# A change to a kernel

A Trainium2 kernel in Tile for eight cores. Each change is traced through the code before it is run; then its result is given, and at the end why.

## The inputs

From the reference program:

~~~python
kernel_name = 'mk_hybrid_d1_jaxref_r8_314518'
~~~

The reference program's inputs, by name, type and shape, before any split over the cores:

~~~text
L0_attn_a_x: bfloat16 [1, 2048, 128]
L0_attn_a_W_K: bfloat16 [16, 64, 128]
L0_attn_a_W_Q: bfloat16 [16, 64, 128]
L0_attn_a_W_V: bfloat16 [16, 64, 128]
L0_attn_a_W_O: bfloat16 [128, 1024]
L0_attn_b_w_qkv: bfloat16 [384, 128]
L0_attn_b_b_qkv: bfloat16 [384]
L0_attn_b_w_out: bfloat16 [128, 128]
L0_attn_b_b_out: bfloat16 [128]
L0_ffn_w_red: bfloat16 [128, 16]
L0_ffn_wg: bfloat16 [8, 16]
L0_ffn_w1: bfloat16 [8, 128, 512]
L0_ffn_b1: bfloat16 [8, 512]
L0_ffn_w2: bfloat16 [8, 512, 128]
L0_ffn_b2: bfloat16 [8, 128]
~~~

## The kernel

This version passes the check below. Parts that the changes do not touch are left out, as marked.

~~~python
from contextlib import ExitStack
import concourse.bass as bass
from concourse import mybir
from concourse.kernels.custom_comms.mesh import (
    tile_mesh_allgather_device,
    tile_mesh_alltoall_device,
)
F32 = mybir.dt.float32
BF = mybir.dt.bfloat16
U32 = mybir.dt.uint32
AF = mybir.ActivationFunctionType
ALU = mybir.AluOpType
AX = mybir.AxisListType
CORES = ("core_a", "core_b", "hbm")
GROUPS = [list(range(8))]
# ... lines 16 to 24 left out
H = mybir.dt.float16
I32 = mybir.dt.int32
ET = mybir.EngineType
S4_SAFE = (75.0 / 16.0) ** 4
def _build(ctx, tc, ins, outs):
# ... lines 30 to 32 left out
    sb = ctx.enter_context(tc.tile_pool(name="sb", bufs=1))
    wk = ctx.enter_context(tc.tile_pool(name="wk", bufs=3))
    psS = ctx.enter_context(tc.tile_pool(name="psS", bufs=2, space=bass.MemoryType.PSUM))
    psZ = ctx.enter_context(tc.tile_pool(name="psZ", bufs=1, space=bass.MemoryType.PSUM))
    psM = ctx.enter_context(tc.tile_pool(name="psM", bufs=1, space=bass.MemoryType.PSUM))
    psD = ctx.enter_context(tc.tile_pool(name="psD", bufs=1, space=bass.MemoryType.PSUM))
    def s_tile(nm, dt=F32):
        return psS.tile([128, 2, 512 if dt == F32 else 1024], dt, tag="s", name=nm)
    def z_tile(nm):
        return psZ.tile([128, 2, 512], F32, tag="z", name=nm)
    def m_tile(nm, dt=F32):
        return psM.tile([128, 512 if dt == F32 else 1024], dt, tag="m", name=nm)
    def d_tile(nm, dt=F32):
        return psD.tile([128, 512 if dt == F32 else 1024], dt, tag="d", name=nm)
    mm = nc.tensor.matmul
    tr = nc.tensor.transpose
    V = nc.vector
    stt = nc.vector.scalar_tensor_tensor
    nc.scalar.preload_act_table_set("natural_log_exp_and_others")
    xs = sb.tile([128, 16, 128], BF, name="xs")
    xv = x[0, :, :].rearrange("(j b p) d -> j p b d", j=4, p=128)
    wqkv_a = sb.tile([128, 3, 128], BF, name="wqkv_a")
    load = nc.sync.dma_start
    load(out=xs[:, 0:4, :], in_=xv[0])
    for i, nm in enumerate(("L0_attn_a_W_Q", "L0_attn_a_W_K", "L0_attn_a_W_V")):
        load(out=wqkv_a[:, i, :], in_=ins[nm].rearrange("h e d -> (h e) d"))
    for j in range(1, 4):
        load(out=xs[:, 4 * j : 4 * j + 4, :], in_=xv[j])
    wo = sb.tile([128, 8, 128], BF, name="wo")
    load(out=wo[:], in_=ins["L0_attn_a_W_O"].rearrange("m (c f) -> m c f", c=8))
    wred = sb.tile([128, 16], BF, name="wred")
    load(out=wred[:], in_=ins["L0_ffn_w_red"][:, :])
    wg = sb.tile([8, 16], BF, name="wg")
    load(out=wg[:], in_=ins["L0_ffn_wg"][:, :])
    w1r = sb.tile([128, 8, 512], BF, name="w1r")
    w1b = sb.tile([128, 8, 512], BF, name="w1b")
    w2 = sb.tile([128, 8, 4, 128], BF, name="w2")
    w1d, w2d = ins["L0_ffn_w1"], ins["L0_ffn_w2"]
    load(out=w1r[0:1, :, :], in_=ins["L0_ffn_b1"][:, :].unsqueeze(0))
    for hf in range(2):
        es = slice(4 * hf, 4 * hf + 4)
        load(out=w1r[1:128, es, :], in_=w1d[es, 1:128, :].rearrange("e d f -> d e f"))
        load(out=w1b[1:128, es, :], in_=w1d[es, 0, :].partition_broadcast(127))
    pid_sp = nc.sync.partition_id()
    xo = sb.tile([128, 2, 128], BF, name="xo")
    for j in range(4):
        load(out=xo[64 * (j % 2) : 64 * (j % 2) + 64, j // 2, :],
             in_=x[0, bass.ds(pid_sp * 64 + 512 * j, 64), :])
    for e in range(8):
        load(out=w2[:, e], in_=w2d[e].rearrange("(k p) d -> p k d", p=128))
    b2r = sb.tile([128, 1024], BF, name="b2r")
    wl = sb.tile([128, 3, 128], BF, name="wl")
    load(out=wl[:], in_=ins["L0_attn_b_w_qkv"].rearrange("(c o) d -> o c d", c=3))
    bl = sb.tile([128, 3], BF, name="bl")
    load(out=bl[:], in_=ins["L0_attn_b_b_qkv"].rearrange("(c o) -> o c", c=3))
    wob = sb.tile([128, 128], BF, name="wob")
# ... lines 89 to 105 stand in the diff
    e8 = sb.tile([128, 8], F32, name="e8")
    V.memset(e8[:], 2.718281828459045)
    onesf = sb.tile([128, 128], F32, name="onesf")
    V.memset(onesf[:], 1.0)
    caus = sb.tile([128, 2, 128], BF, name="caus")
    V.memset(caus[:], 1.0)
    nc.gpsimd.affine_select(out=caus[:], in_=caus[:], compare_op=ALU.is_ge, fill=0.0, base=0,
# ... lines 113 to 184 stand in the diff
        V.tensor_scalar(out=cneg[:], in0=pcm[:, 0:128], scalar1=-1.0, scalar2=1e30, op0=ALU.add, op1=ALU.mult)
        for j in range(4):
            zn = wk.tile([128, 4, 2, 64], H, tag="zn", bufs=2, name=f"szn{j}")
            for q4 in range(4):
                qb = 4 * j + q4
                for h in range(2):
                    hr_ = slice(64 * h, 64 * h + 64)
                    S = wk.tile([128, 2048], F32, tag="sS", bufs=1, name=f"sS{qb}_{h}")
                    for kc in range(0, qb + 1, 4):
                        w = 128 * min(4, qb + 1 - kc)
                        ps = m_tile(f"sps{qb}_{h}_{kc}")
                        mm(ps[:, 0:w], QT[hr_, 128 * qb : 128 * qb + 128], KT[hr_, 128 * kc : 128 * kc + w],
                           start=True, stop=True)
                        V.tensor_copy(S[:, 128 * kc : 128 * kc + w], ps[:, 0:w])
                    n = 128 * (qb + 1)
                    V.tensor_add(S[:, n - 128 : n], S[:, n - 128 : n], cneg[:])
                    mxs = wk.tile([128, 3], F32, tag="mxs", name=f"smx{qb}_{h}")
                    V.tensor_reduce(out=mxs[:, 0:1], in_=S[:, 0:n], axis=AX.X, op=ALU.max)
                    V.tensor_scalar(out=mxs[:, 1:2], in0=mxs[:, 0:1], scalar1=-0.125, scalar2=None, op0=ALU.mult)
                    P = wk.tile([128, 2048], BF, tag="sP", bufs=1, name=f"sP{qb}_{h}")
                    nc.scalar.activation(P[:, 0:n], S[:, 0:n], AF.Exp, scale=0.125, bias=mxs[:, 1:2],
                                         accum_out=mxs[:, 2:3])
                    zz = d_tile(f"szz{qb}_{h}")
                    for kb in range(qb + 1):
                        pp = m_tile(f"spp{qb}_{h}_{kb}", BF)
                        tr(pp[:, 0:128], P[:, 128 * kb : 128 * kb + 128], idb[:])
                        PT = wk.tile([128, 128], BF, tag="sPT", bufs=2, name=f"sPT{qb}_{h}_{kb}")
                        V.tensor_copy(PT[:], pp[:, 0:128])
                        mm(zz[:, 0:64], PT[:], VV[:, kb, h, 0:64], start=(kb == 0), stop=(kb == qb))
                    V.reciprocal(mxs[:, 0:1], mxs[:, 2:3])
                    V.tensor_scalar(out=zn[:, q4, h, :], in0=zz[:, 0:64], scalar1=mxs[:, 0:1], scalar2=None,
                                    op0=ALU.mult)
            pz = m_tile(f"spz{j}", H)
# ... lines 218 to 299 stand in the diff
        nc.gpsimd.affine_select(out=c64[64 * g : 64 * g + 64, :], in_=c64[64 * g : 64 * g + 64, :],
                                compare_op=ALU.is_ge, fill=0.0, base=0,
                                pattern=[[1, 64]], channel_multiplier=-1)
    hm = sb.tile([128, 16], F32, name="hm")
    nc.gpsimd.memset(hm[:], 1.0)
    nc.gpsimd.affine_select(out=hm[:], in_=hm[:], compare_op=ALU.is_ge, fill=0.0, base=0,
                            pattern=[[-8, 16]], channel_multiplier=1)
    nc.gpsimd.affine_select(out=hm[:], in_=hm[:], compare_op=ALU.is_ge, fill=0.0, base=7,
                            pattern=[[8, 16]], channel_multiplier=-1)
    hr = sb.tile([128, 4], F32, name="hr")
    V.tensor_reduce(out=hr[:], in_=hm[:].rearrange("p (g i) -> p i g", i=4), axis=AX.X, op=ALU.add)
    row0 = sb.tile([128, 128], BF, name="row0")
    nc.gpsimd.memset(row0[:], 0.0)
    nc.gpsimd.memset(row0[0:1, :], 1.0)
    iota8 = sb.tile([128, 8], F32, name="iota8")
    nc.gpsimd.iota(iota8[:], pattern=[[1, 8]], base=0, channel_multiplier=0, allow_small_or_imprecise_dtypes=True)
    nc.gpsimd.memset(w1b[0:1, :, :], 0.0)
    W1 = sb.tile([128, 8, 512], H, name="W1")
    for e in range(8):
        nc.gpsimd.tensor_tensor(out=W1[:, e, :], in0=w1r[:, e, :], in1=w1b[:, e, :], op=ALU.subtract)
    nc.gpsimd.memset(b2r[:], 0.0)
    load(out=b2r[0:1, :], in_=ins["L0_ffn_b2"].rearrange("e d -> (e d)").unsqueeze(0))
    xnt = {}
    for nm in ("m1b0", "lb0", "m2b0", "m1b1", "lb1", "m2b1"):
        xnt[nm] = sb.tile([128, 128], F32, name="xn_" + nm)
        nc.gpsimd.memset(xnt[nm][:, 0:1], 1.0)
    va2 = []
    for b in range(2):
        va = sb.tile([128, 2, 16, 9], H, name=f"va{b}")
        nc.gpsimd.memset(va[:], 0.0)
        for g in range(2):
            nc.gpsimd.memset(va[64 * g : 64 * g + 64, g, :, 8:9], 1.0)
        va2.append(va)
    before = sb.tile([128, 8, 8], F32, name="before")
# ... lines 334 to 340 stand in the diff
    nc.gpsimd.memset(Wm[:, :, 8:9, 0:1], 1.0)
    for g in range(2):
        V.tensor_copy(Wm[:, g, 0:8, g], before[:, bass.ds(pid_dve, 1), :].rearrange("p o c -> p (o c)"))
# ... lines 344 to 393 stand in the diff
        for j in (2 * b, 2 * b + 1):
            p0 = 64 * (j % 2)
# ... lines 396 to 401 stand in the diff
    def norm(src, nm, mk):
        xn = xnt[nm[-4:] if nm[-4:] in xnt else nm[-3:]]
        st = wk.tile([128, 6], F32, tag="st1", name=pfx + nm + "st")
        ag = wk.tile([128, 4], F32, tag="ag1", name=pfx + nm + "ag")
# ... lines 406 to 418 stand in the diff
        copy(xf[:], t[:, 0:128])
        lg = t[:, 128:136]
        mm(lg, xf[:], G[:], start=True, stop=True, skip_group_check=True)
        mx = wk.tile([128, 8], F32, tag="mx", name=pfx + nm + "mx")
        ix = wk.tile([128, 8], U32, tag="ix", name=pfx + nm + "ix")
        u = wk.tile([128, 8], F32, tag="u", name=pfx + nm + "u")
        eu = wk.tile([128, 8], F32, tag="eu", name=pfx + nm + "eu")
# ... lines 426 to 437 stand in the diff
        return oh, g
    def accumulate(acc, y, g, e, nm, dst):
        if dst is None:
            na = wk.tile([128, 128], F32, tag="acc" + nm[-2:], name=f"{nm}acc{e}")
            dst = na[:]
# ... lines 443 to 450 stand in the diff
            for i in range(4):
                e = 4 * hf + i
                mm(bc[:, 128 * i : 128 * i + 128], oh[:, e : e + 1].to_broadcast([128, 128]), idh[:],
# ... lines 454 to 466 stand in the diff
            mm(y[:], row0[:], b2r[:, 512 * eg : 512 * eg + 512], start=True, stop=False, skip_group_check=True)
# ... lines 468 to 479 stand in the diff
               skip_group_check=True)
        hps = []
        for pr in range(4):
            hp = s_tile(f"{nm}h{pr}")
            for i in range(2):
                for f in range(4):
                    mm(hp[:, i, 128 * f : 128 * f + 128], W1[:, 2 * pr + i, 128 * f : 128 * f + 128], xb[:],
# ... lines 487 to 493 stand in the diff
            nc.scalar.activation(hs[:], hps[pr][:], AF.Gelu)
            for i in range(2):
                e = 2 * pr + i
                y = zt[:, e // 4, 128 * (e % 4) : 128 * (e % 4) + 128]
                for f in range(4):
                    mm(y, hs[:, i, 128 * f : 128 * f + 128], w2[:, e, f, :], start=False, stop=(f == 3),
                       skip_group_check=True)
                acc = accumulate(acc, y, g, e, nm, dst if e == 7 else None)
# ... lines 502 to 508 stand in the diff
        mm(t[:, 256:512], xb[:], wlT[:, 1:3, :].rearrange("p a b -> p (a b)"), start=True, stop=True,
           skip_group_check=True)
        for c in range(2):
            mm(t[:, 128 * c : 128 * c + 128], wlT[:, c, :], xb[:], start=True, stop=True, skip_group_check=True)
        E = sb.tile([128, 384], F32, name=pfx + nm + "E")
# ... lines 514 to 519 stand in the diff
            V.tensor_copy(va[64 * g : 64 * g + 64, g, :, 0:8],
                          t[64 * g : 64 * g + 64, 384:512].rearrange("p (h e) -> p h e", h=16))
# ... lines 522 to 527 stand in the diff
        st = sb.tile([128, 2, 9], F32, name=pfx + nm + "st_")
        V.tensor_mul(stm[:], pst[:, 0:288].rearrange("p (g h e) -> p g h e", g=2, h=16),
                     hm[:].unsqueeze(1).unsqueeze(3).to_broadcast([128, 2, 16, 9]))
# ... lines 531 to 541 stand in the diff
                    ts = slice(64 * par, 64 * par + 64)
                    mm(view[64 * par : 64 * par + 64, k, 0:256], qkT[gs, 1, ts], Qx[gs, :, ts],
                       start=True, stop=True, skip_group_check=True, tile_position=(32 * rg, 64 * par))
            n = len(rgs)
# ... lines 546 to 556 stand in the diff
                     Wm[:].rearrange("p a c g -> p a (c g)").unsqueeze(3).to_broadcast([128, 2, 18, 9]))
        pre = sb.tile([128, 2, 9], F32, name=pfx + nm + "pre")
        V.tensor_reduce(out=pre[:], in_=sw[:].rearrange("p a c e -> p a e c"), axis=AX.X, op=ALU.add)
        Sx = sb.tile([128, 2, 16, 9], BF, name=pfx + nm + "Sx")
        V.tensor_mul(Sx[:], pre[:].unsqueeze(2).to_broadcast([128, 2, 16, 9]),
                     hm[:].unsqueeze(1).unsqueeze(3).to_broadcast([128, 2, 16, 9]))
# ... lines 563 to 568 stand in the diff
        pcv = pc[:, 0:144].rearrange("p (h e) -> p h e", e=9)
        V.tensor_scalar_add(den[:], pcv[:, :, 8], 1e-6)
# ... lines 571 to 580 stand in the diff
        V.tensor_add(x3[:], pob[:, 0:128], x2b[:])
        return x3[:]
    def scores_d(nm):
        for rg in range(4):
            t = d_tile(f"{nm}pS{rg}")
            yield (rg,), t[:].unsqueeze(1)
    def scores_s(nm):
        for pr in range(2):
            t = s_tile(f"{nm}pS{pr}")
            yield (2 * pr, 2 * pr + 1), t
    def s1_tile(nm, dt=F32):
        return s_tile(nm, dt)[:, 0, :]
    def finish(b, x4):
        fin = sb.tile([128, 8, 128], BF, name=pfx + f"fin{b}")
        tile_mesh_allgather_device(tc, fin[:], x4, "R p f -> S p R f", replica_groups=GROUPS, stream=pfx + f"fin{b}")
        ov = out[0, 1024 * b : 1024 * b + 1024, :].rearrange("(g c t) d -> g t c d", g=2, c=8)
        for g in range(2):
            (nc.sync if g == 0 else nc.scalar).dma_start(out=ov[g], in_=fin[64 * g : 64 * g + 64])
    def carry():
# ... lines 600 to 617 stand in the diff
        send2 = [sb.tile([128, 512], H, name=f"slow_send{j}") for j in range(4)]
        slow_attention(send2)
        recv.clear()
# ... lines 621 to 629 stand in the diff
~~~

## The check

Each version is built for the chip and then run in the instruction-level simulator with its race detector on. The run must end, and the outputs must be finite and agree with the reference within bounds. A version can fail by a data race, a semaphore race, a deadlock, NaN or inf, wrong values, a read of memory that it has not written, or a refusal by the build. The simulator fills memory that was never written with NaN and refuses most reads of bytes that still belong to an earlier tile. Tile gives a tile its slot at its first write; tiles of one tag take their slots in the order in which the code first writes them, while other ready work may be reordered; a deadlock over slots is found when the kernel is built.

## Change 1, to the kernel above

~~~diff
--- before.py
+++ after.py
@@ -89,17 +89,16 @@
     load(out=wob[:], in_=ins["L0_attn_b_w_out"][:, :])
     bob = sb.tile([128, 128], BF, name="bob")
     load(out=bob[:], in_=ins["L0_attn_b_b_out"][:].partition_broadcast(128))
+    pid_dve = nc.vector.partition_id()
     idf = sb.tile([128, 128], F32, name="idf")
     V.memset(idf[:], 0.0)
     nc.gpsimd.affine_select(out=idf[:], in_=idf[:], compare_op=ALU.not_equal, fill=1.0, base=0,
                             pattern=[[-1, 128]], channel_multiplier=1)
     idb = sb.tile([128, 128], BF, name="idb")
     idh = sb.tile([128, 128], H, name="idh")
-    V.tensor_copy(idh[:], idf[:])
-    V.tensor_copy(idb[:], idf[:])
     epsc = sb.tile([128, 1], F32, name="epsc")
     V.memset(epsc[:], 1e-5)
-    mhalf = sb.tile([128, 4], F32, name="mhalf")
+    mhalf = sb.tile([128, 8], F32, name="mhalf")
     V.memset(mhalf[:], -0.5)
     neg1 = sb.tile([128, 1], F32, name="neg1")
     V.memset(neg1[:], -1.0)
@@ -113,72 +112,75 @@
                             pattern=[[0, 2], [1, 128]], channel_multiplier=-1)
     VV = sb.tile([128, 16, 2, 65], H, name="VV")
     nc.gpsimd.memset(VV[:, :, :, 64:65], 1.0)
-    pw = m_tile("pw", BF)
-    for i in range(3):
-        tr(pw[:, 128 * i : 128 * i + 128], wqkv_a[:, i, :], idb[:])
     wT = sb.tile([128, 3, 128], BF, name="wT")
-    V.tensor_copy(wT[:].rearrange("p a b -> p (a b)"), pw[:, 0:384])
     xT = sb.tile([128, 2048], H, name="xT")
     QT = sb.tile([128, 2048], H, name="QT")
     KT = sb.tile([128, 2048], H, name="KT")
-    def prep(j, fast, apply_eng, t_x, t_k, t_q, t_v):
-        b0 = 4 * j
-        st = wk.tile([128, 4, 6], F32, tag="st4", name=f"st{j}")
+    def prep_stats(js):
+        n = 4 * len(js)
+        nm = "".join(map(str, js))
+        st = wk.tile([128, n, 6], F32, tag=f"st{n}", name=f"st{nm}_{len(recv)}")
+        s = wk.tile([128, 4, n], F32, tag=f"lns{n}", name=f"lns{nm}_{len(recv)}")
+        r = wk.tile([128, 2, n], F32, tag=f"lnr{n}", name=f"lnr{nm}_{len(recv)}")
+        d, v = s[:, 0, :], s[:, 1, :]
+        def bn(k):
+            V.bn_stats(out=st[:, k, :], in_=xs[:, 4 * js[0] + k, :])
+        def small(fast):
+            V.tensor_sub(d, st[:, :, 1], st[:, :, 4])
+            V.tensor_add(v, st[:, :, 2], st[:, :, 5])
+            V.tensor_add(s[:, 3, :], st[:, :, 1], st[:, :, 4])
+            stt(out=d, in0=d, scalar=32.0, in1=d, op0=ALU.mult, op1=ALU.mult)
+            V.tensor_add(v, v, d)
+            if fast:
+                nc.scalar.activation(s[:, 2, :], v, AF.Ln, scale=1.0 / 128, bias=epsc[:])
+                nc.scalar.activation(r[:, 0, :], s[:, 2, :], AF.Exp, scale=-0.5)
+            else:
+                V.tensor_scalar(out=s[:, 2, :], in0=v, scalar1=1.0 / 128, scalar2=1e-5, op0=ALU.mult, op1=ALU.add)
+                nc.gpsimd.tensor_tensor(out=r[:, 0, :], in0=s[:, 2, :], in1=mhalf[:, 0:n], op=ALU.pow)
+        def nmr():
+            stt(out=r[:, 1, :], in0=s[:, 3, :], scalar=-0.5, in1=r[:, 0, :], op0=ALU.mult, op1=ALU.mult)
+        return r, bn, small, nmr
+    def prep_apply(j, r, k0, engs):
+        xn = wk.tile([128, 4, 128], H, tag="xn", name=f"xn{j}_{len(recv)}")
         for b in range(4):
-            V.bn_stats(out=st[:, b, :], in_=xs[:, b0 + b, :])
-        s = wk.tile([128, 4, 4], F32, tag="lns4", name=f"lns{j}")
-        d, v = s[:, 0, :], s[:, 1, :]
-        V.tensor_sub(d, st[:, :, 1], st[:, :, 4])
-        V.tensor_add(v, st[:, :, 2], st[:, :, 5])
-        V.tensor_add(s[:, 3, :], st[:, :, 1], st[:, :, 4])
-        stt(out=d, in0=d, scalar=32.0, in1=d, op0=ALU.mult, op1=ALU.mult)
-        V.tensor_add(v, v, d)
-        r = wk.tile([128, 2, 4], F32, tag="lnr4", name=f"lnr{j}")
-        if fast:
-            nc.scalar.activation(s[:, 2, :], v, AF.Ln, scale=1.0 / 128, bias=epsc[:])
-            nc.scalar.activation(r[:, 0, :], s[:, 2, :], AF.Exp, scale=-0.5)
-        else:
-            V.tensor_scalar(out=s[:, 2, :], in0=v, scalar1=1.0 / 128, scalar2=1e-5, op0=ALU.mult, op1=ALU.add)
-            nc.gpsimd.tensor_tensor(out=r[:, 0, :], in0=s[:, 2, :], in1=mhalf[:], op=ALU.pow)
-        stt(out=r[:, 1, :], in0=s[:, 3, :], scalar=-0.5, in1=r[:, 0, :], op0=ALU.mult, op1=ALU.mult)
-        xn = wk.tile([128, 4, 128], H, tag="xn", name=f"xn{j}")
-        for b in range(4):
-            apply_eng.tensor_scalar(out=xn[:, b, :], in0=xs[:, b0 + b, :], scalar1=r[:, 0, b : b + 1],
-                                    scalar2=r[:, 1, b : b + 1], op0=ALU.mult, op1=ALU.add)
-        pt = t_x(f"pt{j}", H)
+            if engs[b] is nc.scalar:
+                nc.scalar.activation(xn[:, b, :], xs[:, 4 * j + b, :], AF.Identity, scale=r[:, 0, k0 + b : k0 + b + 1],
+                                     bias=r[:, 1, k0 + b : k0 + b + 1])
+            else:
+                engs[b].tensor_scalar(out=xn[:, b, :], in0=xs[:, 4 * j + b, :], scalar1=r[:, 0, k0 + b : k0 + b + 1],
+                                      scalar2=r[:, 1, k0 + b : k0 + b + 1], op0=ALU.mult, op1=ALU.add)
+        return xn
+    def prep_xT(j, xn, mk):
+        pt = mk(f"pt{j}_{len(recv)}", H)
         for b in range(4):
             tr(pt[:, 128 * b : 128 * b + 128], xn[:, b, :], idh[:])
+        V.tensor_copy(xT[:, 512 * j : 512 * j + 512], pt[:, 0:512])
+    def prep_qk(j, i, dst, pq, copies):
         cs = slice(512 * j, 512 * j + 512)
-        V.tensor_copy(xT[:, cs], pt[:, 0:512])
-        pq = t_q(f"pq{j}")
-        mm(pq[:], wT[:, 0, :], xT[:, cs], start=True, stop=True)
-        if fast:
-            nc.scalar.copy(QT[:, cs], pq[:])
-        else:
-            V.tensor_copy(QT[:, cs], pq[:])
-        pk = t_k(f"pk{j}")
-        mm(pk[:], wT[:, 1, :], xT[:, cs], start=True, stop=True)
-        V.tensor_copy(KT[:, cs], pk[:])
-        pv = t_v(f"pv{j}")
+        mm(pq, wT[:, i, :], xT[:, cs], start=True, stop=True)
+        for eng, lo, hi in copies:
+            (eng.copy if eng is nc.scalar else eng.tensor_copy)(dst[:, 512 * j + lo : 512 * j + hi], pq[:, lo:hi])
+    def prep_v(j, mk):
+        pv = mk(f"pv{j}_{len(recv)}")
         for b in range(4):
             mm(pv[:, 128 * b : 128 * b + 128], xT[:, 512 * j + 128 * b : 512 * j + 128 * b + 128], wT[:, 2, :],
                start=True, stop=True, skip_group_check=True)
-        V.tensor_copy(VV[:, b0 : b0 + 4, :, 0:64], pv[:].rearrange("p (b h e) -> p b h e", b=4, h=2))
-    def halves(mk, nm):
-        cell = {}
-        def get(i):
-            def f(_nm, _dt=F32):
-                if "t" not in cell:
-                    cell["t"] = mk(nm)
-                return cell["t"][:, i, :]
-            return f
-        return get(0), get(1)
-    sA = halves(s_tile, "pqk0")
-    prep(0, True, V, m_tile, sA[0], sA[1], d_tile)
+        V.tensor_copy(VV[:, 4 * j : 4 * j + 4, :, 0:64], pv[:].rearrange("p (b h e) -> p b h e", b=4, h=2))
+    def prep(j, mk):
+        r, bn, small, nmr = prep_stats((j,))
+        for k in range(4):
+            bn(k)
+        small(True)
+        nmr()
+        prep_xT(j, prep_apply(j, r, 0, [V] * 4), mk)
+        prep_qk(j, 0, QT, mk(f"spq{j}")[:], [(V, 0, 512)])
+        prep_qk(j, 1, KT, mk(f"spk{j}")[:], [(V, 0, 512)])
+        prep_v(j, mk)
+    recv = []
     send = [sb.tile([128, 512], H, name=f"send{j}") for j in range(4)]
     def slow_attention(send2):
         for j in range(4):
-            prep(j, True, V, m_tile, m_tile, m_tile, m_tile)
+            prep(j, m_tile)
         pcm = m_tile("pcm", BF)
         tr(pcm[:, 0:128], caus[:, 0, :], idb[:])
         cneg = sb.tile([128, 128], F32, name="cneg")
@@ -218,82 +220,100 @@
             for q4 in range(4):
                 tr(pz[:, 128 * q4 : 128 * q4 + 128], zn[:, q4].rearrange("p h e -> p (h e)"), idh[:])
             V.tensor_copy(send2[j][:], pz[:, 0:512])
-    recv = []
     def exchange(j, src, stream):
         rv = sb.tile([128, 8, 64], H, name="recv" + stream)
         tile_mesh_alltoall_device(tc, rv[:], src[:].rearrange("p (s t) -> p s t", s=8),
                                   replica_groups=GROUPS, stream=stream)
         recv.append(rv)
-    def attend(j):
-        nkb = 4 * j + 4
-        z = z_tile(f"z{j}")
-        first = [True, True]
-        pend = []
-        def pv_step(kb, P):
-            c0 = max(0, kb - 4 * j)
-            for h in range(2):
-                for qb in range(c0, 4):
-                    mm(z[:, h, 65 * qb : 65 * qb + 65], P[:, h, 128 * (qb - c0) : 128 * (qb - c0) + 128],
-                       VV[:, kb, h, :], start=first[h], stop=(kb == 4 * j + qb), skip_group_check=True)
-                    first[h] = False
-        for kb in range(nkb):
-            c0 = max(0, kb - 4 * j)
-            w = 512 - 128 * c0
-            S = s_tile(f"S{j}_{kb}")
-            ks = slice(128 * kb, 128 * kb + 128)
-            qs = slice(512 * j + 128 * c0, 512 * j + 512)
-            for h in range(2):
-                mm(S[:, h, 0:w], KT[64 * h : 64 * h + 64, ks], QT[64 * h : 64 * h + 64, qs], start=True, stop=True)
-            P = wk.tile([128, 2, 512], BF, tag="P", bufs=4, name=f"P{j}_{kb}")
-            nc.scalar.activation(P[:, :, 0:w], S[:, :, 0:w], AF.Exp, scale=0.125)
-            if kb >= 4 * j:
-                V.tensor_mul(P[:, :, 0:128], P[:, :, 0:128], caus[:])
-            pend.append((kb, P))
-            if len(pend) > 1:
-                pv_step(*pend.pop(0))
-        pv_step(*pend.pop(0))
-        zv = z[:, :, 0:260].rearrange("p h (q e) -> p h q e", q=4)
+    units = [(j, kb) for j in range(4) for kb in range(4 * j + 4)]
+    Ss, Ps, zs, norms = {}, {}, {}, []
+    def score(i):
+        j, kb = units[i]
+        c0 = max(0, kb - 4 * j)
+        w = 512 - 128 * c0
+        S = Ss[i] = s_tile(f"S{i}")
+        for h in range(2):
+            mm(S[:, h, 0:w], KT[64 * h : 64 * h + 64, 128 * kb : 128 * kb + 128],
+               QT[64 * h : 64 * h + 64, 512 * j + 128 * c0 : 512 * j + 512], start=True, stop=True)
+    def soft(i):
+        j, kb = units[i]
+        c0 = max(0, kb - 4 * j)
+        w = 512 - 128 * c0
+        P = Ps[i] = wk.tile([128, 2, 512], BF, tag="P", bufs=5, name=f"P{i}")
+        nc.scalar.activation(P[:, :, 0:w], Ss.pop(i)[:, :, 0:w], AF.Exp, scale=0.125)
+        if kb >= 4 * j:
+            V.tensor_mul(P[:, :, 0:128], P[:, :, 0:128], caus[:])
+    def values(i):
+        j, kb = units[i]
+        c0 = max(0, kb - 4 * j)
+        if kb == 0:
+            zs[j] = z_tile(f"z{j}")
+        z, P = zs[j], Ps.pop(i)
+        for h in range(2):
+            for qb in range(c0, 4):
+                mm(z[:, h, 65 * qb : 65 * qb + 65], P[:, h, 128 * (qb - c0) : 128 * (qb - c0) + 128],
+                   VV[:, kb, h, :], start=(kb == 0 and qb == 0), stop=(kb == 4 * j + qb), skip_group_check=True)
+        if kb == 4 * j + 3:
+            norms.append(normalise(j))
+    def normalise(j):
+        zv = zs[j][:, :, 0:260].rearrange("p h (q e) -> p h q e", q=4)
         rl = wk.tile([128, 2, 4], F32, tag="rl", name=f"rl{j}")
         V.reciprocal(rl[:], zv[:, :, :, 64])
         zn = wk.tile([128, 4, 2, 64], H, tag="zn", bufs=2, name=f"zn{j}")
         for h in range(2):
             V.tensor_mul(zn[:, :, h, :], zv[:, h, :, 0:64],
                          rl[:, h, :].unsqueeze(2).to_broadcast([128, 4, 64]))
+        yield
         pz = m_tile(f"pz{j}", H)
         for qb in range(4):
             tr(pz[:, 128 * qb : 128 * qb + 128], zn[:, qb].rearrange("p h e -> p (h e)"), idh[:])
         V.tensor_copy(send[j][:], pz[:, 0:512])
         exchange(j, send[j], f"a{j}")
-    sB = halves(s_tile, "pqk1")
-    prep(1, False, V, d_tile, sB[0], sB[1], m_tile)
-    attend(0)
-    prep(2, False, V, d_tile, d_tile, d_tile, d_tile)
-    attend(1)
-    prep(3, False, V, d_tile, d_tile, d_tile, d_tile)
-    pm = z_tile("pm")
-    for h in range(2):
-        hs_ = slice(64 * h, 64 * h + 64)
-        mm(pm[:, h, 0:128], wqkv_a[hs_, 0, :], wqkv_a[hs_, 1, :], start=True, stop=True)
-    Mh = sb.tile([128, 2, 128], BF, name="Mh")
-    V.tensor_copy(Mh[:], pm[:, :, 0:128])
-    pm2 = d_tile("pm2")
-    for h in range(2):
-        mm(pm2[:, 128 * h : 128 * h + 128], Mh[:, h, :], Mh[:, h, :], start=True, stop=True, skip_group_check=True)
-    sqj = sb.tile([128, 2, 128], F32, name="sqj")
-    sq4 = sb.tile([128, 2], F32, name="sq4")
-    for h in range(2):
-        nc.scalar.activation(sqj[:, h, :], pm2[:, 128 * h : 128 * h + 128], AF.Square, accum_out=sq4[:, h : h + 1])
-    pm3 = d_tile("pm3")
-    mm(pm3[:, 0:2], onesf[:], sq4[:], start=True, stop=True)
-    badf = sb.tile([128, 2], F32, name="badf")
-    V.tensor_scalar(out=badf[:], in0=pm3[:, 0:2], scalar1=S4_SAFE, scalar2=0.0, op0=ALU.is_lt,
-                    op1=ALU.is_equal)
-    badm = sb.tile([128, 1], F32, name="badm")
-    V.tensor_reduce(out=badm[:], in_=badf[:], axis=AX.X, op=ALU.max)
-    badg = sb.tile([128, 8, 1], F32, name="badg")
-    tile_mesh_allgather_device(tc, badg[:], badm[:], "R p f -> S p R f", replica_groups=GROUPS, stream="bad")
+    def step(gens, n=1):
+        for _ in range(n):
+            while gens:
+                try:
+                    next(gens[0])
+                    break
+                except StopIteration:
+                    gens.pop(0)
+    def run(gen):
+        try:
+            while True:
+                next(gen)
+        except StopIteration as e:
+            return e.value
     badi = sb.tile([128, 1], I32, name="badi")
-    V.tensor_reduce(out=badi[0:1, :], in_=badg[0:1].rearrange("p a b -> p (a b)"), axis=AX.X, op=ALU.max)
+    def flag_g():
+        Mh = sb.tile([128, 2, 128], BF, name="Mh")
+        for h, mk in ((0, d_tile), (1, m_tile)):
+            pm = mk(f"pm{h}")
+            mm(pm[:, 0:128], wqkv_a[64 * h : 64 * h + 64, 0, :], wqkv_a[64 * h : 64 * h + 64, 1, :], start=True,
+               stop=True)
+            V.tensor_copy(Mh[:, h, :], pm[:, 0:128])
+        yield
+        pm2 = d_tile("pm2")
+        for h in range(2):
+            mm(pm2[:, 128 * h : 128 * h + 128], Mh[:, h, :], Mh[:, h, :], start=True, stop=True,
+               skip_group_check=True)
+        sqc = sb.tile([128, 256], F32, name="sqc")
+        sqj = sb.tile([128, 2, 128], F32, name="sqj")
+        sq4 = sb.tile([128, 2], F32, name="sq4")
+        V.tensor_copy(sqc[:], pm2[:, 0:256])
+        V.tensor_mul(sqj[:].rearrange("p a b -> p (a b)"), sqc[:], sqc[:])
+        V.tensor_reduce(out=sq4[:], in_=sqj[:], axis=AX.X, op=ALU.add)
+        yield
+        pm3 = d_tile("pm3")
+        mm(pm3[:, 0:2], onesf[:], sq4[:], start=True, stop=True)
+        badf = sb.tile([128, 2], F32, name="badf")
+        badm = sb.tile([128, 1], F32, name="badm")
+        V.tensor_scalar(out=badf[:], in0=pm3[:, 0:2], scalar1=S4_SAFE, scalar2=0.0, op0=ALU.is_lt, op1=ALU.is_equal)
+        V.tensor_reduce(out=badm[:], in_=badf[:], axis=AX.X, op=ALU.max)
+        badg = sb.tile([128, 8, 1], F32, name="badg")
+        tile_mesh_allgather_device(tc, badg[:], badm[:], "R p f -> S p R f", replica_groups=GROUPS, stream="bad")
+        yield
+        flags.append(badg)
+    flags = []
     c64 = sb.tile([128, 64], H, name="c64")
     nc.gpsimd.memset(c64[:], 1.0)
     for g in range(2):
@@ -334,7 +354,6 @@
     nc.gpsimd.memset(before[:], 1.0)
     nc.gpsimd.affine_select(out=before[:], in_=before[:], compare_op=ALU.is_gt, fill=0.0, base=0,
                             pattern=[[1, 8], [-1, 8]], channel_multiplier=0)
-    pid_dve = nc.vector.partition_id()
     Wm = sb.tile([128, 2, 9, 2], F32, name="Wm")
     nc.gpsimd.memset(Wm[:], 0.0)
     nc.gpsimd.memset(Wm[:, 1, 0:8, 0:1], 1.0)
@@ -344,50 +363,57 @@
     sta = [sb.tile([128, 9, 18], F32, name=f"sta{b}") for b in range(2)]
     for b in range(2):
         nc.gpsimd.memset(sta[b][:, 8, :], 0.0)
-    po = d_tile("po", BF)
-    for c in range(8):
-        tr(po[:, 128 * c : 128 * c + 128], wo[:, c, :], idb[:])
     woT = sb.tile([128, 8, 128], BF, name="woT")
-    V.tensor_copy(woT[:].rearrange("p a b -> p (a b)"), po[:])
-    pg = d_tile("pg", BF)
-    tr(pg[0:16, 0:128], wred[:], idb[:])
-    wredT = sb.tile([16, 128], F32, name="wredT")
-    V.tensor_copy(wredT[:], pg[0:16, 0:128])
-    wredC = sb.tile([16, 128], F32, name="wredC")
-    V.tensor_scalar(out=wredC[:], in0=wredT[:], scalar1=wredT[:, 0:1], scalar2=None, op0=ALU.subtract)
-    wgf = sb.tile([8, 16], F32, name="wgf")
-    sq = sb.tile([8, 16], F32, name="sq")
-    nw = sb.tile([8, 2], F32, name="nw")
-    V.tensor_copy(wgf[:], wg[:])
-    V.tensor_mul(sq[:], wgf[:], wgf[:])
-    V.tensor_reduce(out=nw[:, 0:1], in_=sq[:], axis=AX.X, op=ALU.add)
-    V.tensor_scalar_max(nw[:, 0:1], nw[:, 0:1], 1e-8)
-    nc.gpsimd.tensor_tensor(out=nw[:, 1:2], in0=nw[:, 0:1], in1=mhalf[0:8, 0:1], op=ALU.pow)
-    V.tensor_scalar(out=wgf[:], in0=wgf[:], scalar1=nw[:, 1:2], scalar2=None, op0=ALU.mult)
-    pg2 = d_tile("pg2")
-    tr(pg2[0:16, 0:8], wgf[:], idf[0:8, 0:8])
-    wgT = sb.tile([16, 8], F32, name="wgT")
-    V.tensor_copy(wgT[:], pg2[0:16, 0:8])
-    pg3 = d_tile("pg3")
-    mm(pg3[:, 0:8], wredC[:], wgT[:], start=True, stop=True)
     G = sb.tile([128, 8], F32, name="G")
-    V.tensor_copy(G[:], pg3[:, 0:8])
-    wl2 = sb.tile([128, 3, 128], H, name="wl2")
-    wlc = sb.tile([128, 3], F32, name="wlc")
-    V.tensor_copy(wlc[:], wl[:, :, 0])
-    for c in range(3):
-        V.tensor_scalar(out=wl2[:, c, :], in0=wl[:, c, :], scalar1=wlc[:, c : c + 1], scalar2=None,
-                        op0=ALU.subtract)
-    V.tensor_scalar_add(wl2[:, 0:2, 0], bl[:, 0:2], 1.0)
-    V.tensor_copy(wl2[:, 2:3, 0], bl[:, 2:3])
-    wobh = sb.tile([128, 128], H, name="wobh")
-    V.tensor_copy(wobh[:], wob[:])
-    pl = d_tile("pl", H)
-    for c in range(3):
-        tr(pl[:, 128 * c : 128 * c + 128], wl2[:, c, :], idh[:])
-    tr(pl[:, 384:512], wobh[:], idh[:])
     wlT = sb.tile([128, 4, 128], H, name="wlT")
-    V.tensor_copy(wlT[:].rearrange("p a b -> p (a b)"), pl[:, 0:512])
+    def weights_g():
+        for hf in range(2):
+            po = d_tile(f"po{hf}", BF)
+            for c in range(4):
+                tr(po[:, 128 * c : 128 * c + 128], wo[:, 4 * hf + c, :], idb[:])
+            V.tensor_copy(woT[:, 4 * hf : 4 * hf + 4, :].rearrange("p a b -> p (a b)"), po[:, 0:512])
+            yield
+        pg = d_tile("pg", BF)
+        tr(pg[0:16, 0:128], wred[:], idb[:])
+        wredT = sb.tile([16, 128], F32, name="wredT")
+        V.tensor_copy(wredT[:], pg[0:16, 0:128])
+        wredC = sb.tile([16, 128], F32, name="wredC")
+        V.tensor_scalar(out=wredC[:], in0=wredT[:], scalar1=wredT[:, 0:1], scalar2=None, op0=ALU.subtract)
+        wgf = sb.tile([8, 16], F32, name="wgf")
+        sq = sb.tile([8, 16], F32, name="sq")
+        nw = sb.tile([8, 2], F32, name="nw")
+        V.tensor_copy(wgf[:], wg[:])
+        V.tensor_mul(sq[:], wgf[:], wgf[:])
+        V.tensor_reduce(out=nw[:, 0:1], in_=sq[:], axis=AX.X, op=ALU.add)
+        V.tensor_scalar_max(nw[:, 0:1], nw[:, 0:1], 1e-8)
+        nc.gpsimd.tensor_tensor(out=nw[:, 1:2], in0=nw[:, 0:1], in1=mhalf[0:8, 0:1], op=ALU.pow)
+        yield
+        V.tensor_scalar(out=wgf[:], in0=wgf[:], scalar1=nw[:, 1:2], scalar2=None, op0=ALU.mult)
+        pg2 = d_tile("pg2")
+        tr(pg2[0:16, 0:8], wgf[:], idf[0:8, 0:8])
+        wgT = sb.tile([16, 8], F32, name="wgT")
+        V.tensor_copy(wgT[:], pg2[0:16, 0:8])
+        yield
+        pg3 = d_tile("pg3")
+        mm(pg3[:, 0:8], wredC[:], wgT[:], start=True, stop=True)
+        V.tensor_copy(G[:], pg3[:, 0:8])
+        wl2 = sb.tile([128, 3, 128], H, name="wl2")
+        wlc = sb.tile([128, 3], F32, name="wlc")
+        V.tensor_copy(wlc[:], wl[:, :, 0])
+        for c in range(3):
+            V.tensor_scalar(out=wl2[:, c, :], in0=wl[:, c, :], scalar1=wlc[:, c : c + 1], scalar2=None,
+                            op0=ALU.subtract)
+        V.tensor_scalar_add(wl2[:, 0:2, 0], bl[:, 0:2], 1.0)
+        V.tensor_copy(wl2[:, 2:3, 0], bl[:, 2:3])
+        wobh = sb.tile([128, 128], H, name="wobh")
+        V.tensor_copy(wobh[:], wob[:])
+        yield
+        pl = d_tile("pl", H)
+        for c in range(3):
+            tr(pl[:, 128 * c : 128 * c + 128], wl2[:, c, :], idh[:])
+        tr(pl[:, 384:512], wobh[:], idh[:])
+        V.tensor_copy(wlT[:].rearrange("p a b -> p (a b)"), pl[:, 0:512])
+        yield
     pfx = ""
     def out_proj(b, mk):
         pa = mk(pfx + f"pa{b}")
@@ -396,6 +422,7 @@
             for c in range(8):
                 mm(pa[p0 : p0 + 64, 0:128], recv[j][:, c, :], woT[:, c, :], start=(c == 0), stop=(c == 7),
                    skip_group_check=True)
+            yield
         x1 = sb.tile([128, 128], F32, name=pfx + f"x1_{b}")
         V.tensor_add(x1[:], pa[:, 0:128], xo[:, b, :])
         return x1[:]
@@ -406,13 +433,16 @@
         V.bn_stats(out=st[:], in_=src)
         V.bn_aggr(out=ag[:, 0:2], in_=st[:])
         V.tensor_scalar_add(ag[:, 2:3], ag[:, 1:2], 1e-5)
+        yield
         nc.gpsimd.tensor_tensor(out=ag[:, 3:4], in0=ag[:, 2:3], in1=mhalf[:, 0:1], op=ALU.pow)
         V.tensor_scalar(out=xn[:, 1:128], in0=src[:, 1:128], scalar1=ag[:, 0:1], scalar2=ag[:, 3:4],
                         op0=ALU.subtract, op1=ALU.mult)
+        yield
         t = mk(nm + "xT")
         tr(t[:, 0:128], xn[:], idf[:])
         xb = wk.tile([128, 128], H, tag="xb" + nm[-2:], name=pfx + nm + "xb")
         V.tensor_copy(xb[:], t[:, 0:128])
+        yield
         return t, xb
     def gate(t, nm, copy):
         xf = wk.tile([128, 128], F32, tag="xf", name=pfx + nm + "xf")
@@ -426,12 +456,14 @@
         sm = wk.tile([128, 3], F32, tag="sm", name=pfx + nm + "sm")
         g = wk.tile([128, 8], F32, tag="g", name=pfx + nm + "g")
         oh = wk.tile([128, 8], H, tag="oh", name=pfx + nm + "oh")
+        yield
         V.max(out=mx[:], in_=lg)
         V.tensor_scalar(out=u[:], in0=lg, scalar1=mx[:, 0:1], scalar2=None, op0=ALU.subtract)
         nc.gpsimd.tensor_tensor(out=eu[:], in0=e8[:], in1=u[:], op=ALU.pow)
         V.max_index(out=ix[:], in_max=mx[:], in_values=lg)
         V.tensor_copy(sm[:, 0:1], ix[:, 0:1])
         V.tensor_scalar(out=oh[:], in0=iota8[:], scalar1=sm[:, 0:1], scalar2=None, op0=ALU.is_equal)
+        yield
         V.tensor_reduce(out=sm[:, 1:2], in_=eu[:], axis=AX.X, op=ALU.add)
         V.reciprocal(sm[:, 2:3], sm[:, 1:2])
         V.tensor_scalar(out=g[:], in0=oh[:], scalar1=sm[:, 2:3], scalar2=None, op0=ALU.mult)
@@ -443,8 +475,8 @@
         stt(out=dst, in0=y, scalar=g[:, e : e + 1], in1=acc, op0=ALU.mult, op1=ALU.add)
         return dst
     def moe_masked(src, nm, mk, dst):
-        t, xb = norm(src, nm, mk)
-        oh, g = gate(t, nm, V.tensor_copy)
+        t, xb = (yield from norm(src, nm, mk))
+        oh, g = yield from gate(t, nm, V.tensor_copy)
         xm = sb.tile([128, 8, 128], H, name=pfx + nm + "xm")
         for hf in range(2):
             bc = mk(f"{nm}bc{hf}")
@@ -454,13 +486,18 @@
                    start=True, stop=True, skip_group_check=True)
             V.tensor_mul(xm[:, 4 * hf : 4 * hf + 4, :], bc[:].rearrange("p (e t) -> p e t", e=4),
                          xb[:].unsqueeze(1).to_broadcast([128, 4, 128]))
+            yield
         hp = mk(nm + "h")
         for f in range(4):
+            if f:
+                yield
             for e in range(8):
                 mm(hp[:, 128 * f : 128 * f + 128], W1[:, e, 128 * f : 128 * f + 128], xm[:, e, :],
                    start=(f == 0 and e == 0), stop=(e == 7), skip_group_check=True)
         hs = wk.tile([128, 512], H, tag="hm", bufs=1, name=pfx + nm + "hs")
+        yield
         nc.scalar.activation(hs[:], hp[:], AF.Gelu)
+        yield
         acc = src
         for eg in range(2):
             y = mk(f"{nm}y{eg}")
@@ -468,12 +505,16 @@
             for f in range(4):
                 mm(y[:].rearrange("p (e d) -> p e d", e=4), hs[:, 128 * f : 128 * f + 128],
                    w2[:, 4 * eg : 4 * eg + 4, f, :], start=False, stop=(f == 3), skip_group_check=True)
+                if f % 2:
+                    yield
             for i in range(4):
                 e = 4 * eg + i
                 acc = accumulate(acc, y[:, 128 * i : 128 * i + 128], g, e, nm, dst if e == 7 else None)
+                if i % 2:
+                    yield
         return acc
     def moe_dense(src, nm, mk, dst):
-        t, xb = norm(src, nm, mk)
+        t, xb = yield from norm(src, nm, mk)
         zt = z_tile(nm + "y")
         for eg in range(2):
             mm(zt[:, eg, :], row0[:], b2r[:, 512 * eg : 512 * eg + 512], start=True, stop=False,
@@ -487,7 +528,7 @@
                        start=True, stop=True, skip_group_check=True)
             hps.append(hp)
             if pr == 0:
-                oh, g = gate(t, nm, nc.scalar.copy)
+                oh, g = yield from gate(t, nm, nc.scalar.copy)
         acc = src
         for pr in range(4):
             hs = wk.tile([128, 2, 512], H, tag="hd", name=f"{nm}hs{pr}")
@@ -502,7 +543,7 @@
         return acc
     def lin_attn(b, x2, mk, mk2, scores):
         nm = f"{pfx}lb{b}"
-        t0, xb = norm(x2, nm, mk)
+        t0, xb = yield from norm(x2, nm, mk)
         x2b = sb.tile([128, 128], F32, name=pfx + f"x2b{b}")
         nc.gpsimd.tensor_tensor(out=x2b[:], in0=x2, in1=bob[:], op=ALU.add)
         t = mk2(nm + "qkv")
@@ -514,6 +555,7 @@
         kt = sb.tile([128, 128], H, name=pfx + nm + "kt")
         qkT = sb.tile([128, 2, 128], H, name=pfx + nm + "qkT")
         va = va2[b]
+        yield
         nc.scalar.activation(E[:, 256:384], t[:, 256:384], AF.Exp, bias=neg1[:])
         nc.scalar.activation(E[:, 0:256], t[:, 0:256], AF.Exp, bias=neg1[:])
         for g in range(2):
@@ -522,6 +564,7 @@
         stt(out=kt[:], in0=E[:, 256:384], scalar=1.0, in1=t[:, 256:384], op0=ALU.min, op1=ALU.max)
         stt(out=qkT[:].rearrange("p a b -> p (a b)"), in0=E[:, 0:256], scalar=1.0, in1=t[:, 0:256],
             op0=ALU.min, op1=ALU.max)
+        yield
         pst = mk(nm + "pst")
         mm(pst[:, 0:288], kt[:], va[:].rearrange("p g h e -> p (g h e)"), start=True, stop=True)
         stm = sb.tile([128, 2, 16, 9], F32, name=pfx + nm + "stm")
@@ -531,11 +574,13 @@
         V.tensor_reduce(out=st[:], in_=stm[:].rearrange("p g h e -> p g e h"), axis=AX.X, op=ALU.add)
         tile_mesh_allgather_device(tc, sta[b][:, 0:8, :], st[:].rearrange("p g e -> p (g e)"), "R p f -> S p R f",
                                    replica_groups=GROUPS, stream=pfx + f"st{b}")
+        yield
         Qx = sb.tile([128, 4, 128], H, name=pfx + nm + "Qx")
         for i in range(4):
             V.tensor_scalar(out=Qx[:, i, :], in0=qkT[:, 0, :], scalar1=hr[:, i : i + 1], scalar2=None, op0=ALU.mult)
         A = sb.tile([128, 16, 64], BF, name=pfx + nm + "A")
         for rgs, view in scores(nm):
+            yield
             for k, rg in enumerate(rgs):
                 gs = slice(32 * rg, 32 * rg + 32)
                 for par in range(2):
@@ -546,11 +591,13 @@
             V.tensor_mul(A[:, 4 * rgs[0] : 4 * rgs[0] + 4 * n, :].rearrange("p (k i) t -> p k i t", k=n),
                          view[:, :, 0:256].rearrange("p k (i t) -> p k i t", t=64),
                          c64[:].unsqueeze(1).unsqueeze(1).to_broadcast([128, n, 4, 64]))
+        yield
         pc = mk(nm + "pc")
         for par in range(2):
             for h in range(16):
                 mm(pc[64 * par : 64 * par + 64, 9 * h : 9 * h + 9], A[:, h, :], va[:, par, h, :],
                    start=(h == 0), stop=False, skip_group_check=True)
+        yield
         sw = sb.tile([128, 2, 18, 9], F32, name=pfx + nm + "sw")
         V.tensor_mul(sw[:], sta[b][:].rearrange("p c (g e) -> p (c g) e", g=2).unsqueeze(1)
                      .to_broadcast([128, 2, 18, 9]),
@@ -563,6 +610,7 @@
         for par in range(2):
             mm(pc[64 * par : 64 * par + 64, 0:144], qkT[:, 0, 64 * par : 64 * par + 64],
                Sx[:, par].rearrange("p h e -> p (h e)"), start=False, stop=True, skip_group_check=True)
+        yield
         den = sb.tile([128, 16], F32, name=pfx + nm + "den")
         rden = sb.tile([128, 16], F32, name=pfx + nm + "rden")
         cx = sb.tile([128, 128], H, name=pfx + nm + "cx")
@@ -571,10 +619,12 @@
         V.reciprocal(rden[:], den[:])
         V.tensor_mul(cx[:].rearrange("p (h e) -> p h e", h=16), pcv[:, :, 0:8],
                      rden[:].unsqueeze(2).to_broadcast([128, 16, 8]))
+        yield
         pct = mk(nm + "pct", H)
         tr(pct[:, 0:128], cx[:], idh[:])
         cxT = sb.tile([128, 128], H, name=pfx + nm + "cxT")
         V.tensor_copy(cxT[:], pct[:, 0:128])
+        yield
         pob = mk(nm + "pob")
         mm(pob[:, 0:128], cxT[:], wlT[:, 3, :], start=True, stop=True)
         x3 = sb.tile([128, 128], F32, name=pfx + nm + "x3")
@@ -600,18 +650,102 @@
         V.tensor_reduce(out=sta[1][:, 8, 0:9], in_=sta[0][:].rearrange("p c (g e) -> p e c g", g=2), axis=AX.XY,
                         op=ALU.add)
     x4 = [sb.tile([128, 128], BF, name=f"x4_{b}") for b in range(2)]
-    x1 = out_proj(0, d_tile)
-    x2 = moe_masked(x1, "m1b0", d_tile, None)
-    attend(2)
-    x3 = lin_attn(0, x2, d_tile, d_tile, scores_d)
-    attend(3)
+    def prep_rest():
+        yield
+        r, bn, small, nmr = prep_stats((2, 3))
+        for k in range(4):
+            bn(k)
+        yield
+        for k in range(4, 8):
+            bn(k)
+        small(False)
+        yield
+        yield
+        nmr()
+        xn = prep_apply(2, r, 0, [V] * 4)
+        xn3 = prep_apply(3, r, 4, [nc.gpsimd] * 4)
+        yield
+        for j in (2, 3):
+            prep_xT(j, xn if j == 2 else xn3, d_tile)
+            yield
+            prep_qk(j, 0, QT, d_tile(f"pq{j}")[:], [(V, 0, 512)])
+            yield
+            prep_qk(j, 1, KT, d_tile(f"pk{j}")[:], [(V, 0, 512)])
+            yield
+            prep_v(j, d_tile)
+            yield
+    def block0():
+        yield from weights_g()
+        for _ in range(3):
+            yield
+        x1 = yield from out_proj(0, d_tile)
+        x2 = yield from moe_masked(x1, "m1b0", d_tile, None)
+        tail.append(lin_attn(0, x2, d_tile, d_tile, scores_d))
+    tail = []
+    with tc.manual_schedule(engines={ET.PE, ET.Activation, ET.DVE}):
+        tr_w = m_tile("pw", BF)
+        r0, bn0, small0, nmr0 = prep_stats((0,))
+        r1, bn1, small1, nmr1 = prep_stats((1,))
+        for k in range(4):
+            bn0(k)
+        small0(True)
+        V.tensor_copy(idh[:], idf[:])
+        V.tensor_copy(idb[:], idf[:])
+        nmr0()
+        for i in range(3):
+            tr(tr_w[:, 128 * i : 128 * i + 128], wqkv_a[:, i, :], idb[:])
+        xn0 = prep_apply(0, r0, 0, [V, nc.scalar, V, nc.scalar])
+        V.tensor_copy(wT[:].rearrange("p a b -> p (a b)"), tr_w[:, 0:384])
+        for k in range(2):
+            bn1(k)
+        prep_xT(0, xn0, d_tile)
+        sA = s_tile("pqk0")
+        prep_qk(0, 0, QT, sA[:, 0, :], [(nc.scalar, 0, 512)])
+        prep_qk(0, 1, KT, sA[:, 1, :], [(V, 0, 128), (V, 128, 512)])
+        score(0)
+        for k in range(2, 4):
+            bn1(k)
+        small1(False)
+        prep_v(0, m_tile)
+        soft(0)
+        nmr1()
+        xn1 = prep_apply(1, r1, 0, [V, nc.gpsimd, V, nc.gpsimd])
+        score(1)
+        prep_xT(1, xn1, d_tile)
+        soft(1)
+        score(2)
+        prep_qk(1, 0, QT, m_tile("pq1")[:], [(nc.scalar, 0, 512)])
+        values(0)
+        soft(2)
+        score(3)
+        prep_qk(1, 1, KT, d_tile("pk1")[:], [(V, 0, 512)])
+        values(1)
+        soft(3)
+        score(4)
+        prep_v(1, m_tile)
+        values(2)
+        sides = [prep_rest(), flag_g(), block0()]
+        N = len(units)
+        for i in range(4, N):
+            soft(i)
+            if i + 1 < N:
+                score(i + 1)
+            values(i - 1)
+            step(norms)
+            step(sides, 2 if i < 12 else 1)
+        values(N - 1)
+        run(norms[0])
+    while sides:
+        step(sides)
+    x3 = run(tail[0])
+    V.tensor_reduce(out=badi[0:1, :], in_=flags[0][0:1].rearrange("p a b -> p (a b)"), axis=AX.X, op=ALU.max)
     carry()
-    y1 = out_proj(1, m_tile)
-    y2 = moe_dense(y1, "m1b1", m_tile, None)
-    moe_masked(x3, "m2b0", d_tile, x4[0][:])
+    y1 = run(out_proj(1, m_tile))
+    y2 = run(moe_dense(y1, "m1b1", m_tile, None))
+    run(moe_masked(x3, "m2b0", d_tile, x4[0][:]))
     finish(0, x4[0][:])
-    y3 = lin_attn(1, y2, m_tile, s1_tile, scores_s)
-    moe_dense(y3, "m2b1", m_tile, x4[1][:])
+    y3 = run(lin_attn(1, y2, m_tile, s1_tile, scores_s))
+    run(moe_dense(y3, "m2b1", m_tile, x4[1][:]))
     finish(1, x4[1][:])
     bad = nc.values_load(badi[0:1, 0:1], engines=[ET.PE, ET.Activation, ET.DVE, ET.Pool, ET.SP], min_val=0, max_val=1)
     with tc.If(bad > 0):
@@ -621,9 +755,9 @@
         pfx = "slow_"
         for j in range(4):
             exchange(j, send2[j], f"slow_a{j}")
-        x3 = lin_attn(0, moe_masked(out_proj(0, d_tile), "m1b0", d_tile, None), d_tile, d_tile, scores_d)
+        x3 = run(lin_attn(0, run(moe_masked(run(out_proj(0, d_tile)), "m1b0", d_tile, None)), d_tile, d_tile, scores_d))
         carry()
-        y3 = lin_attn(1, moe_masked(out_proj(1, d_tile), "m1b1", d_tile, None), d_tile, d_tile, scores_d)
+        y3 = run(lin_attn(1, run(moe_masked(run(out_proj(1, d_tile)), "m1b1", d_tile, None)), d_tile, d_tile, scores_d))
         for b, v in enumerate((x3, y3)):
-            moe_masked(v, f"m2b{b}", d_tile, x4[b][:])
+            run(moe_masked(v, f"m2b{b}", d_tile, x4[b][:]))
             finish(b, x4[b][:])
~~~

### Trace

1. Hunks in order.
- `pid_dve` moves up; the `idh`/`idb` copies leave setup; `mhalf` grows from 4 to 8 columns.
- `prep` is split into `prep_stats`, `prep_apply`, `prep_xT`, `prep_qk` and `prep_v`, with new tags `st8`, `lns8`, `lnr8`. The `pw` transposes move.
- `attend` becomes `score`/`soft`/`values`/`normalise` over 40 units; tag `P` goes from 4 to 5 buffers. The flag code becomes `flag_g`, with `sqc` new and the squares on the vector engine.
- Weight setup becomes `weights_g`; `po` is done in two halves.
- `out_proj`, `norm`, `gate`, `moe_*` and `lin_attn` become generators.
- The driver puts PE, ACT and DVE in `manual_schedule` and steps the side generators; the tail and the slow path use `run`.

2. New or moved names. `idb` is written by `V.tensor_copy(idb[:], idf[:])` before `tr(tr_w[...], ..., idb[:])`, and `idh` before `prep_xT(0, ...)`. No other printed use runs earlier: functions such as `weights_g`, `normalise` and `slow_attention` are only defined there and called later. `wT` is copied from `tr_w[:, 0:384]` before the first `prep_qk`. `recv = []` precedes every call that evaluates `len(recv)`. `flags` is bound before `flag_g` first runs. `mhalf[:, 0:n]` with n = 8 fits the new width. `pid_dve` still precedes its use in `Wm`.

3. Statistics for blocks 2 and 3. `prep_stats((2, 3))` has n = 8 and reads `xs[:, 8 + k, :]`, k = 0..7, so columns 8 to 15. `r` is [128, 2, 8]; block 3 uses `k0 = 4`, so columns 4..7. The eight `bn` calls fill all of `st` before `small(False)`, and `nmr()` comes after the power that writes `r[:, 0, :]`. Every slice has a writer.

4. Does any engine's fixed order form a cycle in the prologue? DVE: four `bn0`, `small0`, identity copies, `nmr0` (needs ACT Ln and Exp, which need only `small0`), half of `xn0`, then the `wT` copy (needs the three PE transposes, which need the earlier `idb`). ACT: Ln, Exp, its two `xn0` slices, the QT copy, `soft(0)`. PE: `tr_w`, the `xT` transposes, Q, K, `score(0)`, `prep_v(0)`. `soft(0)` follows `score(0)`, and its mask on DVE follows the exponent. `nmr1` waits for the GpSimd power, whose inputs come from `small1`, earlier on DVE. Each wait points to something earlier in the code.

5. S slots: tag "s" has two slots. `sA` takes one, `S0` the other. `score(1)` needs `sA` released: its readers are the ACT copy to QT and two DVE copies to KT, all written before it. `score(2)` needs `S0`, read by `soft(0)`, already issued. Middle trip, i = 20: `soft(20)`, then `score(21)` takes the slot of S19, read by `soft(19)` one trip earlier. Last trip, i = 39: no score; `values(38)`, then `values(39)`. At most three P tiles are live against five.

6. Are Q, K and V traced before use? `score(4)` is unit (1,0); `prep_qk(1, 0)` precedes it. Units 8..11 use KT and VV blocks 4..7, done before the loop. `score(12)` is issued at i = 11, before that trip's `step(sides)`. Two steps a trip from i = 4 give 14 steps by the end of i = 10. `prep_rest` yields once at start, after the first bn, after `small`, once bare, after apply, then four times per block: 13 yields. Q2 comes at step 7 (i = 7), V2 at step 9, V3 at step 13 (i = 10). The 14th step pops it and starts `flag_g`. The margin is ample: `score(24)` comes at i = 23.

7. Is z overwritten before it is normalised? psZ has one slot. `values(3)` runs at i = 4, appends `normalise(0)`, and `step(norms)` in that same trip runs its reciprocal and multiplies. `values(4)` writes z1 at i = 5. The same holds for 11 at i = 12 and 23 at i = 24. `values(39)` is followed by `run(norms[0])`; `normalise(2)` was popped at i = 26, so index 0 is `normalise(3)`. Start flags: `kb == 0 and qb == 0` gives one clearing matmul per h, in each h's own bank. The Trainium skill's PSUM page says such a clear covers a whole bank's bits in the written quadrants; later columns then overwrite on first touch, as needed.

8. Does `out_proj(0)` index `recv` too early? Steps 14 to 16 are `flag_g`; step 17 (i = 12) appends to `flags` and runs the first `weights_g` half. Six weight segments reach step 22 (i = 17), three bare yields reach i = 20, and `recv[0]` is read at i = 21, `recv[1]` at i = 22. `exchange(1)` is traced in the second part of `normalise(1)`, at i = 13. `out_proj(1)` runs after the loop, with all four present. A PE stall on an arriving exchange cannot close a circle through the printed lines, since each core's send is traced earlier. The bodies of the mesh helpers are not shown.

9. One-slot tags held across yields. `d` is held by `pa0`, the `norm` tile and later ones; the sides run strictly one after another, because `step` only advances `gens[0]`. `normalise` uses `m`, and opens and closes `pz` without a yield between. `flag_g` opens `pm1` in `m` and copies it within one segment. In the prologue `m` goes pw, pv0, pq1, pv1, and `d` goes pt0, pt1, pk1, each copied out before the next. In `moe_masked`, `t` is last read by `V.max_index` before `bc0` is written. No slot cycle.

10. Operands. `AF.Identity` takes [128,1] fp32 scale and bias; the skill's ScalarE page allows pointer operands for both and puts identity in every table set. GpSimd's `prep_apply` touches only SBUF (`xs`, `r`, `xn`), and so does its power. `sqc` copies `pm2` out of PSUM before `tensor_mul(sqc, sqc)`, so the two-PSUM-input rule is not met. `tensor_reduce` on [128,2,128] gives [128,2], matching `sq4`.

11. The fourth `xn` tile takes `xn0`'s slot with three buffers; `xn0`'s readers are the transposes of `prep_xT(0)`, long past. Tag `hm` holds one tile, consumed by both eg halves before reuse.

12. Generators called plainly? `run` wraps each `out_proj`, `moe_*` and `lin_attn` in the tail and slow path; inside, `norm` and `gate` use `yield from`. `block0` appends `lin_attn` to `tail`, `while sides` drains it, then `run(tail[0])` returns x3. `flags[0]` exists by then. `pfx` changes only in the slow branch, after every fast generator has ended.

13. Space: P adds 2048 bytes, `sqc` 1024, the n = 8 tags 576 + 384 + 192: about 4.1 KiB. The total cannot be formed from the printed lines; the growth is small.

14. Weighing: no data or slot fault was found. The riskiest new access is the QT read of `score(12)`, closed by `prep_qk(j, 0, QT, ...)` at step 7. Next is z reuse, closed by `step(norms)` directly after `values(i - 1)`. What remains open is how the unseen helpers behave under `manual_schedule`. The forecast is a pass.

Verdict before the run: it passes the check (chance of passing: 77 in 100).

### Result

The version passed the check.

## Why change 1 passed

A near version deadlocked:

~~~text
concourse.bass_interp.DeadlockException: Deadlock detected!
Tile pm_560 (needed by I-561, InstMatmult from kernel.py::291) is waiting for a slot of tag 'z' of pool 'psZ' (bufs=1); all of that tag's slots are held by z1_413.
If the tiles on a line above must be live at the same time, raise bufs= for their tag or give some of them another tag.
Core 0, ins I-562, InstMatmult from kernel.py::291 deadlocked waiting for instruction I-561, InstMatmult from kernel.py::291 to start in instruction I-562
Core 0, ins I-564, InstTensorCopy from kernel.py::293 deadlocked waiting for instruction I-562, InstMatmult from kernel.py::291 to complete in instruction I-564
[cut]
~~~

From that version to this one:

~~~diff
--- before.py
+++ after.py
@@ -286,10 +286,10 @@
     badi = sb.tile([128, 1], I32, name="badi")
     def flag_g():
-        pm = z_tile("pm")
-        for h in range(2):
-            hs_ = slice(64 * h, 64 * h + 64)
-            mm(pm[:, h, 0:128], wqkv_a[hs_, 0, :], wqkv_a[hs_, 1, :], start=True, stop=True)
         Mh = sb.tile([128, 2, 128], BF, name="Mh")
-        V.tensor_copy(Mh[:], pm[:, :, 0:128])
+        for h, mk in ((0, d_tile), (1, m_tile)):
+            pm = mk(f"pm{h}")
+            mm(pm[:, 0:128], wqkv_a[64 * h : 64 * h + 64, 0, :], wqkv_a[64 * h : 64 * h + 64, 1, :], start=True,
+               stop=True)
+            V.tensor_copy(Mh[:, h, :], pm[:, 0:128])
         yield
         pm2 = d_tile("pm2")
~~~

The easiest place to break was the one-slot tag `"z"`. In this version only `z_tile(f"z{j}")` takes it inside the scheduled loop, and `flag_g` draws its product tiles with `for h, mk in ((0, d_tile), (1, m_tile))`.

The side steps put `flag_g`'s first segment at step 14, in trip i = 10. `z1` is first written by `values(4)` at i = 5 and needs `values(11)` and `normalise(1)`, both at i = 12, before it can be released. At i = 10 tag `d` is past V3's copy. Tag `m` lies between `pz0` (i = 5) and `pz1` (i = 13). Each `pm` is copied to `Mh` before the `yield`.

The near version took `pm = z_tile("pm")` there. Its message names that tile, `pm_560`, waiting for tag 'z' (bufs=1) held by `z1_413`. I-562 waits for I-561, and the `Mh` copy I-564 waits for I-562. The later `values` matmuls that would finish `z1` stand behind I-561 in the code's order, which `tc.manual_schedule` most likely keeps on PE. The message does not print that half of the cycle.

The deciding rule, one slot per buffer and a wait until its holder is done, comes from the message.

On a chip. No chip run of this version is shown, and a pass in the simulator leaves that open.

The trace in hindsight. The forecast was right. Steps 7 and 9 decided it: z is released by `normalise` right after each block's last `values`, and `flag_g`'s tiles sit in `d` and `m`, with the sides run in sequence.

Step 7 is false in "popped at i = 26": `normalise(2)` starts at i = 24 and ends, and is popped, at i = 25. Its conclusion stands. Step 5's "at most three P tiles are live" is a loose bound; the written order gives two.

Step 14 ranked the QT read of `score(12)` first, although step 6 gives it a four-trip margin. The near run shows that the z slot was the nearer risk.

Step 8 left the unprinted mesh helpers open, and step 14 their behaviour under `manual_schedule`. The pass settles both for the simulator only.

To carry over. When a helper is turned into a generator stepped inside a fixed-order loop, find the trip in which each of its tiles is first written, and check that no tile of the same one-slot tag is then waiting for instructions written later.
